# A change to a kernel

A Trainium2 kernel in raw Bass. Each change is traced through the code before it is run; then its result is given, and at the end why.

## The inputs

From the reference program:

~~~python
kernel_name = 'mk_metaformer_d1_conv_nhwc256_r2_f0bee3'
~~~

The reference program's inputs, by name, type and shape:

~~~text
x: float32 [4, 56, 56, 128]
L0_conv_w_reduce: float32 [128, 32]
L0_conv_gamma: float32 [32]
L0_conv_beta: float32 [32]
L0_conv_mean: float32 [32]
L0_conv_var: float32 [32]
L0_conv_w_span: float32 [32, 784]
L0_conv_b_span: float32 [784]
L0_ffn_gate_w: float32 [128, 8]
L0_ffn_gate_b: float32 [8]
L0_ffn_W1: float32 [8, 128, 256]
L0_ffn_b1: float32 [8, 256]
L0_ffn_W2: float32 [8, 256, 128]
L0_ffn_b2: float32 [8, 128]
~~~

## The kernel

This version passes the check below. Parts that the changes do not touch are left out, as marked.

~~~python
from contextlib import ExitStack
import concourse.bass as bass
from concourse import mybir
F32 = mybir.dt.float32
F32R = mybir.dt.float32r
U32 = mybir.dt.uint32
I32 = mybir.dt.int32
ALU = mybir.AluOpType
ACT = mybir.ActivationFunctionType
AX = mybir.AxisListType
def metaformer_kernel(nc, x, w_reduce, gamma, beta, mean, var, w_span, b_span,
                      gate_w, gate_b, W1, b1, W2, b2, out):
    B, H, W, C = x.shape
    CR = w_reduce.shape[1]
    E = gate_w.shape[1]
    HID = W1.shape[2]
    K = 7
    G = w_span.shape[1] // (K * K)
    assert B == 4 and H == 56 and W == 56 and C == 128 and CR == 32 and HID == 256 and E == 8 and G == 16
    LN1_EPS, LN2_EPS, BN_EPS = 1e-6, 1e-5, 1e-3
    NC = H // 8
    PW = W // 8
    STRIPS = 4
    PATCHES = STRIPS * B * PW
    WIN = 14 * 8
    T = 2 * W
    COLS = STRIPS * B
    QUADS = 4
    STEPS = STRIPS * QUADS
    UNITS = H // 4
    KR = 3 * CR + 2
    IMG = 57 + WIN
    GSLOTS = 6
    POS = 16
# ... lines 35 to 39 left out
    ROW = HID + HID + 2 + C
    SLOTS = NT + 1
    LAST = NC - 1
    UNIT = [(g, e) for g in range(4) for e in range(E)]
    BIAS_AT = 4
    BEATS = 16 * QUADS
# ... lines 46 to 61 left out
    MIX_LAG = 3
    def rows_moved(o, span):
        lo, hi = span
        if not lo <= o < hi:
            return range(0)
        return range(part(o - lo, hi - lo, 2 * COLS), part(o - lo + 1, hi - lo, 2 * COLS))
# ... lines 68 to 70 left out
    with ctx:
# ... lines 72 to 75 left out
        def sem(name):
            return ctx.enter_context(nc.semaphore(name))
        xpad = nc.dram_tensor("xpad", [2, 14, ROWS, B * PW * 64], F32, kind="Internal").ap()
# ... lines 79 to 81 left out
        before = sb("before", [T, T])
# ... lines 83 to 93 left out
        wk = sb("wk", [KR, G * IMG], F32R)
# ... lines 95 to 123 left out
        kb_all = sb("kb", [128, GSLOTS * POS * PATCHES])
        kb = kb_all[0:WIN, :]
        win = [sb(f"win{i}", [WIN, HALF]) for i in range(WSLOTS)]
# ... lines 127 to 166 left out
        kg = ctx.enter_context(nc.psum_tensor("kg", [128, 1024], F32))
        kg_bank = [kg[:, 0:512], kg[:, 512:1024]]
# ... lines 169 to 171 left out
        hy_bank = [bank("hy0"), bank("hy1"), bank("hy2")]
# ... lines 173 to 178 left out
        const_loaded = sem("const_loaded")
# ... lines 180 to 184 left out
        rows_zero = sem("rows_zero")
        x_loaded = [sem(f"x_loaded{i}") for i in range(4)]
        xn_out = [[sem(f"xn_out{h}_{i}") for i in range(4)] for h in range(2)]
        win_loaded = [sem(f"win_loaded{i}") for i in range(WSLOTS)]
        t_loaded = [sem(f"t_loaded{i}") for i in range(3)]
        out_stored = [sem(f"out_stored{i}") for i in range(3)]
        xin_loaded = [sem(f"xin_loaded{i}") for i in range(2)]
        y_stored = [sem(f"y_stored{i}") for i in range(2)]
        scattered = sem("scattered")
        got_row = [sem(f"got_row{i}") for i in range(8)]
        ln1_step = sem("ln1_step")
        ve1_ready = sem("ve1_ready")
        pow1_done = sem("pow1_done")
        rstd1_ready = sem("rstd1_ready")
        xn_ready = sem("xn_ready")
        ln2_step = sem("ln2_step")
        ve2_ready = sem("ve2_ready")
        pow2_done = sem("pow2_done")
        rstd2_ready = sem("rstd2_ready")
        tn_ready = sem("tn_ready")
        xt_done = sem("xt_done")
        xnT_ready = sem("xnT_ready")
        feat_done = sem("feat_done")
        feat_read = sem("feat_read")
# ... lines 209 to 214 stand in the diff
        t_added = sem("t_added")
        tnt_done = sem("tnt_done")
        tnT_ready = sem("tnT_ready")
        gate_done = sem("gate_done")
        logits_read = sem("logits_read")
        max_ready = sem("max_ready")
        ex_ready = sem("ex_ready")
        soft_step = sem("soft_step")
        rank_done = sem("rank_done")
        rank_read = sem("rank_read")
        pos_ready = sem("pos_ready")
        xt_pairs = sem("xt_pairs")
        xT_ready = sem("xT_ready")
        weights_in = sem("weights_in")
        h_done = sem("h_done")
        gelu_done = sem("gelu_done")
        y_done = sem("y_done")
        y_out = sem("y_out")
        mixed = sem("mixed")
        blocks_zero = sem("blocks_zero")
        blocks_loaded = sem("blocks_loaded")
        dense_gates = sem("dense_gates")
        gates_turned = sem("gates_turned")
        gates_T_ready = sem("gates_T_ready")
# ... lines 239 to 247 left out
        wk_raw = kb[0:KR, 0:G * K * K]
        wk_hi = kb[0:KR, G * K * K:2 * G * K * K]
        block = ctx.enter_context(nc.Block())
        def cols(tile, lo, count):
            return tile[:, lo * C:(lo + count) * C].rearrange("p (k c) -> p k c", c=C)
        def by_col(tile):
            return tile[:, :].rearrange("p (k e) -> p k e", e=E)
        def h_at(i):
            return hy_bank[i % 3]
        def turned_at(i):
            return hy_bank[i % 3][:, HID:2 * HID]
        def y_at(i):
            return hy_bank[i % 3][:, HID:HID + C]
# ... lines 261 to 273 left out
        def dense_h_bank(u, f):
            return (kg_bank[f], (e_bank, back)[f])[u % 2]
        def expert_cols(e, lo, count):
            return table[:, e * ROW + lo:e * ROW + lo + count]
# ... lines 278 to 281 left out
        def unit_cols(u, lo, count):
            return unit_rows(u)[:, lo * C:(lo + count) * C].rearrange("p (k c) -> p k c", c=C)
# ... lines 284 to 294 left out
        def zero_borders(eng, half, sides=(0, 1)):
            if half == 0 and 0 in sides:
                for row in (0, ROWS - 3):
                    eng.dma_start(xpad[:, :, row:row + 3, :].rearrange("h j r f -> (h j) r f"),
                                  zeros[0:28, 0:B * PW * 64].unsqueeze(1).to_broadcast([28, 3, B * PW * 64])) \
                        .then_inc(zeros_out[0], 16)
            for side in sides:
                pw, j0 = ((0, 0), (PW - 1, 11))[side]
                for j in range(j0, j0 + 3):
                    to = xpad[half, j, 3:3 + H, :].rearrange("r (b p c) -> r b p c", b=B, p=PW)[:, :, pw, :]
                    eng.dma_start(to, zeros[0:H, 0:B * 64].rearrange("p (b c) -> p b c", b=B)) \
                        .then_inc(zeros_out[half], 16)
        @block.sync
        def _(sp):
            def load_x(u):
                if u >= 4:
                    old = u - 4 if u < 6 else u - 2
                    sp.wait_ge(xt_done, 2 * (old + 1))
                    for half in range(2):
                        xn_written(sp, old, half)
                for hh in range(2):
                    for r in range(2):
                        row = 4 * u + 2 * hh + r
                        sp.dma_start(unit_cols(u, 4 * r, 4)[hh * W:(hh + 1) * W],
                                     x[:, row, :, :].rearrange("b w c -> w b c")).then_inc(x_loaded[u % 4], 16)
            def put_xn(u, halves=(0, 1)):
                sp.wait_ge(xn_ready, u + 1)
                for half in halves:
                    for hh in range(2):
                        for pw in range(PW):
                            w0, w1 = max(0, 8 * pw - 3), min(W, 8 * pw + 11)
                            row = 4 * u + 2 * hh + 3
                            j0 = w0 + 3 - 8 * pw
                            to = xpad[half, j0:j0 + w1 - w0, row:row + 2, :]
                            to = to.rearrange("j r (b p c) -> j (r b) p c", b=B, p=PW)[:, :, pw, :]
                            sp.dma_start(to, unit_cols(u, 0, 8)[hh * W + w0:hh * W + w1, :, half * 64:half * 64 + 64]) \
                                .then_inc(xn_out[half][u % 4], 16)
            def load_window(n, half, s):
                k = window_no(n, half, s)
                old = k - WSLOTS
                if old >= 0:
                    n0, m = divmod(old, 8)
                    sp.wait_ge(main_done, STEPS * n0 + 8 * (m // 4) + 4 + m % 4 + 1)
                last = min(UNITS - 1, (4 * n + s + 2) // 2)
                for u in (last - 1, last):
                    if u >= 0:
                        xn_written(sp, u, half)
                if n == 0:
                    for h in range(half + 1):
                        sp.wait_ge(zeros_out[h], 16 * ZEROS[h])
                row = 8 * n + 2 * s
                sp.dma_start(win[k % WSLOTS][:, :],
                             xpad[half, :, row:row + 8, :].rearrange("j r f -> j (r f)")) \
                    .then_inc(win_loaded[k % WSLOTS], 16)
            def load_t(n):
                if n >= 3:
                    sp.wait_ge(out_stored[n % 3], 16 * 8 * (n // 3))
                if n == 2:
                    sp.wait_ge(xt_done, 2 * 4)
                    for u in (2, 3):
                        for half in range(2):
                            xn_written(sp, u, half)
                for a in range(2):
                    for s in range(STRIPS):
                        sp.dma_start(cols(t_row[n % 3], 4 * s, 4)[a * W:(a + 1) * W],
                                     x[:, 8 * n + 2 * s + a, :, :].rearrange("b w c -> w b c")) \
                            .then_inc(t_loaded[n % 3], 16)
            def store_strip(n, s):
                for a in range(2):
                    sp.dma_start(out[:, 8 * n + 2 * s + a, :, :].rearrange("b w c -> w b c"),
                                 cols(t_row[n % 3], 4 * s, 4)[a * W:(a + 1) * W]).then_inc(out_stored[n % 3], 16)
            def store_out(n):
                sp.wait_ge(mixed, 2 * COLS * (n + 1))
                for s in range(STRIPS):
                    store_strip(n, s)
            def load_rows(n, g):
                k = GROUPS * n + g
                if g == 0:
                    sp.wait_ge(scattered, 16 * 2 * COLS * (n + 1))
                if k >= 2:
                    n0, g0 = divmod(k - 2, GROUPS)
                    sp.wait_ge(xt_pairs, PAIRS * n0 + min(PAIRS, 2 * g0 + 2))
                have = min(4, NT - 4 * g)
                sp.dma_start(xin[k % 2][:, 0:have * C].rearrange("p (i c) -> p i c", c=C),
                             xrows[n % 2][4 * g * 128:(4 * g + have) * 128, :].rearrange("(i p) c -> p i c", p=128)) \
                    .then_inc(xin_loaded[k % 2], 16)
            def store_rows(n, g):
                k = GROUPS * n + g
                have = min(4, NT - 4 * g)
                sp.wait_ge(y_out, NT * n + 4 * g + have)
                sp.dma_start(yrows[n % 2][4 * g * 128:(4 * g + have) * 128, :].rearrange("(i p) c -> p i c", p=128),
                             yo[k % 2][:, 0:have * C].rearrange("p (i c) -> p i c", c=C)).then_inc(y_stored[k % 2], 16)
            def zero_rows():
                for i in range(2):
                    rows = xrows[i].rearrange("(p k) c -> p (k c)", p=T)
                    for lo in range(0, XROWS // T, COLS):
                        hi = min(XROWS // T, lo + COLS)
                        sp.dma_start(rows[:, lo * C:hi * C], zeros[:, 0:(hi - lo) * C]).then_inc(rows_zero, 16)
            def load_experts(part_):
                tab = table[:, :].rearrange("p (e k) -> p e k", e=E)
                if part_ == 0:
                    sp.dma_start(tab[:, :, 0:HID], W1.rearrange("e d h -> d e h")).then_inc(expert_loaded, 16)
                elif part_ <= 2:
                    f = part_ - 1
                    sp.dma_start(tab[:, :, HID + f * C:HID + (f + 1) * C],
                                 W2[:, f * 128:(f + 1) * 128, :].rearrange("e p c -> p e c")).then_inc(expert_loaded, 16)
                else:
                    sp.dma_start(tab[:, :, 2 * HID + 2:ROW], b2.partition_broadcast(128)).then_inc(expert_loaded, 16)
                    with nc.allow_non_contiguous_dma(reason="2048 bias values, once"):
                        for f in range(2):
                            sp.dma_start(tab[:, :, 2 * HID + f],
                                         b1[:, f * 128:(f + 1) * 128].rearrange("e p -> p e")).then_inc(expert_loaded, 16)
            load_x(0)
            load_x(1)
            sp.dma_start(wred3[:, :].rearrange("p (a d) -> p a d", a=3),
                         w_reduce.unsqueeze(1).to_broadcast([128, 3, CR])).then_inc(const_loaded, 16)
            for a in range(3):
                sp.dma_start(wk_raw[a * CR:(a + 1) * CR, :], w_span).then_inc(span_loaded, 16)
            sp.dma_start(wk_raw[3 * CR:KR, :], b_span.partition_broadcast(2)).then_inc(span_loaded, 16)
            load_x(2)
            load_x(3)
            sp.wait_ge(zeros_set, 1)
            zero_borders(sp, 0, (1,))
            put_xn(0, (0,))
            put_xn(1, (0,))
# ... lines 420 to 439 stand in the diff
                    if o == 21 and 2 * n + 4 < UNITS:
                        load_x(2 * n + 4)
                    if o == 24 and n + 1 < NC:
                        load_window(n + 1, 0, 0)
                    if n == 0 and o in (26, 30, 34, 38):
                        load_experts((o - 26) // 4)
                    if n == 0 and o == 27:
                        zero_rows()
                    if o == 45 and 2 * n + 4 < UNITS:
                        put_xn(2 * n + 4)
                    if o == 39 and 2 * n + 5 < UNITS:
                        load_x(2 * n + 5)
                    if o in (50, 52, 54) and n + 1 < NC:
                        load_window(n + 1, 0, (o - 48) // 2)
                if o == START - 2 and 0 <= n - 1 < LAST:
                    load_rows(n - 1, 0)
                    load_rows(n - 1, 1)
                if visit(beat):
                    m, i = visit(beat)
                    if i % 4 == 1 and i // 4 + 2 < GROUPS:
                        load_rows(m, i // 4 + 2)
                    if i % 4 == 1 and i > 4:
                        store_rows(m, i // 4 - 1)
                    if i == SLOTS - 1:
                        store_rows(m, GROUPS - 1)
                if o == 2 and 0 <= n - 3 < NC:
                    store_out(n - 3)
                if o == 3 and 0 < n < NC:
                    load_t(n)
                if n == NC and o == 0:
                    sp.wait_ge(blocks_zero, 1)
                    for k in range(4):
                        sp.dma_start(b2_blocks[E * k:E * k + E, k * C:(k + 1) * C], b2).then_inc(blocks_loaded, 16)
            for g in range(4):
                if g == 2:
                    store_out(LAST - 1)
                sp.wait_ge(dense_added, E * (g + 1))
                sp.wait_ge(bias_added, g + 1)
                store_strip(LAST, g)
            for i in range(3):
                sp.wait_ge(out_stored[i], 16 * 8 * len(range(i, NC, 3)))
        @block.gpsimd
        def _(pool):
# ... lines 483 to 504 left out
            def rstd1(u):
# ... lines 506 to 508 left out
                elif u >= 2:
# ... lines 510 to 534 left out
            def keep_pace(beat):
                Q, j = divmod(beat, 16)
                if j % 2 and Q + 1 < QUADS * NC:
                    pool.wait_ge(kg_done, 16 * (Q + 1) + j + 1)
# ... lines 539 to 557 left out
            for beat in range(BEATS * (NC + 1)):
                n, o = divmod(beat, BEATS)
                if n == NC and o == 0:
                    pool.wait_ge(main_done, STEPS * NC)
# ... lines 562 to 567 left out
                if n < NC and o in (53, 57):
# ... lines 569 to 572 left out
                if n < NC:
                    if o == 33 and 2 * n + 4 < UNITS:
                        rstd1(2 * n + 4)
                    if o == 48 and 2 * n + 5 < UNITS:
                        rstd1(2 * n + 5)
        @block.scalar
        def _(act):
# ... lines 580 to 583 left out
            def apply1(u, lo=0, hi=8):
                if lo == 0:
                    act.wait_ge(rstd1_ready, u + 1)
                rs, nb = (rs2, nb2) if early_set2(u) else (rs1, nb1)
                for k in range(lo, hi):
                    ins = act.activation(unit_cols(u, k, 1)[:, 0, :], unit_cols(u, k, 1)[:, 0, :], ACT.Identity,
                                         bias=nb[:, k:k + 1], scale=rs[:, k:k + 1])
                if hi == 8:
                    ins.then_inc(xn_ready, 1)
            def take_xnT(k):
# ... lines 594 to 598 left out
                elif k >= 2:
                    act.wait_ge(feat_done, k - 1)
                act.activation(xnT_at(k)[:, :], feat_bank(k)[:, 0:4 * T], ACT.Copy).then_inc(xnT_ready, 1)
            def features(k):
# ... lines 603 to 605 left out
                if n >= 2:
                    act.wait_ge(kg_done, 64 * (n - 1))
                if k >= 4:
                    act.wait_ge(feat_ready, k)
                elif k >= 2:
                    act.wait_ge(feat_ready, k - 1)
                at = slice((u % 2) * 8 * T + r * 4 * T, (u % 2) * 8 * T + (r + 1) * 4 * T)
                act.activation(rT[n % 2][0:3 * CR, at], feat_bank(k)[0:3 * CR, 0:4 * T], ACT.Relu,
# ... lines 614 to 616 left out
            def take_kernels(Q, p):
                g = 4 * Q + p // 2
                act.wait_ge(kg_done, 16 * Q + 2 * p + 2)
                if g >= GSLOTS:
                    act.wait_ge(main_done, 4 * ((g - GSLOTS) // 4 + 1))
                lo = ((g % GSLOTS) * POS + 8 * (p % 2)) * PATCHES
                act.activation(kb[:, lo:lo + 8 * PATCHES].rearrange("p (h k) -> p h k", h=2),
                               kg[0:WIN, :].rearrange("p (h k) -> p h k", h=2)[:, :, 0:4 * PATCHES], ACT.Copy) \
                    .then_inc(kb_act, 1)
            def apply2(n, g):
# ... lines 627 to 634 left out
                for k in range(4 * g, 4 * g + 4):
                    ins = act.activation(tn[:, k * C:(k + 1) * C], t_row[n % 3][:, k * C:(k + 1) * C], ACT.Identity,
                                         bias=nb2[:, k - 8 * hf:k - 8 * hf + 1], scale=rs2[:, k - 8 * hf:k - 8 * hf + 1])
                ins.then_inc(tn_ready, 1)
            def take_tnT(n, g):
                k = 4 * n + g
                act.wait_ge(tnt_done, k + 1)
                if g == 0:
                    done = min(4 * n + 8, 2 * UNITS)
# ... lines 644 to 652 left out
            def take_pair(n, p):
# ... lines 654 to 658 left out
                at = turned_at(2 * p - 2 if p else SLOTS - 1)
                act.activation(xT_at(p)[:, 0:have * 128], at[:, 0:have * 128], ACT.Copy).then_inc(xT_ready, 1)
            def gelus(n, i):
# ... lines 662 to 664 left out
                    act.wait_ge(y_done, m - 1)
                for f in range(2):
                    ins = act.activation(hT_at(n, i)[:, f * 128:(f + 1) * 128], h_at(i)[:, f * 128:(f + 1) * 128], ACT.Gelu,
                                         bias=staged_at(n, i)[:, 2 * HID + f:2 * HID + f + 1])
                ins.then_inc(gelu_done, 1)
            def expert_visit(n, i):
                if i < NT:
                    gelus(n, i)
                if pair_turned(n, i):
                    take_pair(*pair_turned(n, i))
            act.wait_ge(zeros_set, 1)
            zero_borders(act, 0, (0,))
            act.wait_ge(pool_const, 1)
            act.activation(xnT[:, 0:1], minus_half[:, 0:1], ACT.Copy)
            apply1(0)
            apply1(1)
            take_xnT(0)
            take_xnT(1)
            act.wait_ge(bn_ready, 2)
            features(0)
            apply1(2, 0, 4)
            take_xnT(2)
            features(1)
            apply1(2, 4, 8)
# ... lines 689 to 695 stand in the diff
                Q, j = divmod(beat, 16)
                live = n < NC
                if live and Q + 1 < QUADS * NC and j % 2:
                    take_kernels(Q + 1, j // 2)
                if beat == BEATS + START - 1:
                    take_pair(0, 0)
                if visit(beat):
                    expert_visit(*visit(beat))
                if live:
                    for k in range(4):
                        if o == TURN[k] and 2 * n + 2 + k // 2 < UNITS:
                            take_xnT(2 * (2 * n + 2) + k)
                        if o == REDUCE[k] and 2 * n + 2 + k // 2 < UNITS:
                            features(2 * (2 * n + 2) + k)
                    if o in (1, 3, 5, 7) and 2 * n + 3 < UNITS:
                        apply1(2 * n + 3, o - 1, o + 1)
                    if o in (37, 39, 41, 43) and 2 * n + 4 < UNITS:
                        apply1(2 * n + 4, o - 37, o - 35)
                    if o in (57, 59):
                        take_tnT(n, (o - 57) // 2)
                    if o in (55, 56):
                        apply2(n, o - 55)
                    if o in (60, 61):
                        apply2(n, o - 58)
                    if o == 62:
                        take_tnT(n, 2)
                if 0 <= n - 1 < NC:
# ... lines 723 to 726 left out
            act.wait_ge(main_done, STEPS * NC)
            for u, (g, e) in enumerate(UNIT):
# ... lines 729 to 731 left out
                for f in range(2):
                    ins = act.activation(dense_hT[u % 2][:, f * 4 * T:(f + 1) * 4 * T], dense_h_bank(u, f)[:, 0:4 * T],
                                         ACT.Gelu, bias=expert_cols(e, 2 * HID + f, 1))
                ins.then_inc(dense_gelu, 1)
        @block.vector
        def _(dve):
            def moments(src, st, both_, diff, nm, vi, sq, ve, eps, count, step, ready, parts):
                if 0 in parts:
                    for k in range(8):
                        ins = dve.bn_stats(st[:, 6 * k:6 * k + 6], src[:, k, :])
                    ins.then_inc(step, 1)
# ... lines 743 to 756 left out
            def moments1(u, parts=(0, 1)):
                if 0 in parts:
                    dve.wait_ge(x_loaded[u % 4], 64 * (u // 4 + 1))
                if u >= 4:
                    dve.wait_ge(rstd1_ready, u)
                elif u >= 2:
                    dve.wait_ge(rstd1_ready, u - 1)
                tiles = (st2, both2, diff2, nm2, vi2, sq2, ve2) if early_set2(u) else (st1, both1, diff1, nm1, vi1, sq1, ve1)
                moments(unit_cols(u, 0, 8), *tiles, LN1_EPS, u, ln1_step, ve1_ready, parts)
            def moments2(v, parts):
                n, hf = divmod(v, 2)
                dve.wait_ge(t_added, 2 * (QUADS * n + 3) + hf + 1)
                if v:
                    dve.wait_ge(rstd2_ready, v)
                else:
                    dve.wait_ge(rstd1_ready, 4)
                moments(cols(t_row[n % 3], 8 * hf, 8), st2, both2, diff2, nm2, vi2, sq2, ve2, LN2_EPS, v, ln2_step,
                        ve2_ready, parts)
            def take_conv(t):
                Q = t // STRIPS
                turn = 2 if Q % 3 == 1 else 0
                dve.wait_ge(main_done, t + 1)
                if t >= 2:
                    dve.wait_ge(back_done, t - 1)
                nc.vector.tensor_tensor(conv[t % 2][:, :].rearrange("p (g k) -> p g k", g=4),
# ... lines 782 to 787 stand in the diff
                if q == 0 and hf == 0:
                    dve.wait_ge(t_loaded[n % 3], 16 * 8 * (n // 3 + 1))
                to = cols(t_row[n % 3], 8 * hf, 8)[:, :, 32 * q:32 * q + 32]
                nc.vector.tensor_tensor(to, to, back[0:T, hf * 256:hf * 256 + 256].rearrange("p (k c) -> p k c", c=32),
                                        ALU.add).then_inc(t_added, 1)
            def feat_lo(k):
                dve.wait_ge(feat_read, 2 * k + 2)
                u, r = divmod(k, 2)
                at = slice((u % 2) * 8 * T + r * 4 * T, (u % 2) * 8 * T + (r + 1) * 4 * T)
                low = rT[(u // 2) % 2][2 * CR:3 * CR, at]
                nc.vector.tensor_tensor(low, r_lin_at(k)[2 * CR:3 * CR, :], low.bitcast(F32), ALU.subtract) \
                    .then_inc(feat_ready, 1)
            def logits(v):
                n, hf = divmod(v, 2)
                dve.wait_ge(gate_done, 2 * v + 2)
                nc.vector.tensor_tensor(by_col(lg)[:, 8 * hf:8 * hf + 8, :],
                                        misc[0:T, 448:512].rearrange("p (k e) -> p k e", e=E),
                                        gate_bias[:, :].unsqueeze(1).to_broadcast([T, 8, E]), ALU.add) \
                    .then_inc(logits_read, 1)
            def spread(tile):
                return tile[:, :].unsqueeze(2).to_broadcast([T, COLS, E])
            def by_expert(tile):
                return tile[:, :].rearrange("p (e k) -> p e k", e=E)
            ramp_b = ramp[:, :].unsqueeze(1).to_broadcast([T, COLS, E])
            def soft_max(n):
# ... lines 813 to 865 left out
            def dense_add(u):
# ... lines 867 to 874 left out
                for k in range(4):
                    c = 4 * g + k
                    to = t_row[LAST % 3][:, c * C:(c + 1) * C]
                    ins = dve.scalar_tensor_tensor(out=to, in0=hy_bank[u % 3][0:T, k * C:(k + 1) * C],
                                                   scalar=ex2[:, c * E + e:c * E + e + 1], in1=to,
                                                   op0=ALU.mult, op1=ALU.add)
                ins.then_inc(dense_added, 1)
            def add_bias(g):
                dve.wait_ge(dense_bias, g + 1)
                dve.wait_ge(dense_added, E * g + BIAS_AT + 1)
                to = t_row[LAST % 3][:, 4 * g * C:4 * (g + 1) * C]
                nc.vector.tensor_tensor(to, to, misc[0:T, 0:4 * C], ALU.add).then_inc(bias_added, 1)
# ... lines 887 to 939 left out
            def stage(n, i):
# ... lines 941 to 945 left out
                at = dve.value_load(te[n % 2][0:1, i:i + 1], min_val=0, max_val=(E - 1) * ROW)
                dve.tensor_copy(staged_at(n, i)[:, :], table[:, bass.ds(at, ROW)]).then_inc(weights_in, 1)
            def put_y(n, i):
# ... lines 949 to 953 left out
                at = slice((i % 4) * C, (i % 4 + 1) * C)
                nc.vector.tensor_tensor(yo[g % 2][:, at], y_at(i), staged_at(n, i)[:, 2 * HID + 2:ROW], ALU.add) \
                    .then_inc(y_out, 1)
            def mix(n, i):
# ... lines 958 to 964 left out
                to = t_row[n % 3][:, c * C:(c + 1) * C]
                dve.scalar_tensor_tensor(out=to, in0=got[:, (i % 8) * C:(i % 8 + 1) * C],
                                         scalar=wt[n % 2][:, k * COLS + c:k * COLS + c + 1], in1=to,
# ... lines 968 to 976 left out
            dve.memset(wk[:, :].bitcast(F32), 0.0).then_inc(wk_zero, 1)
# ... lines 978 to 990 left out
            dve.wait_ge(wk_zero, 1)
            image = wk[:, :].rearrange("p (g m) -> p g m", g=G)[:, :, 57:57 + 56]
            image = image.rearrange("p g (j i) -> p g i j", i=8)[:, :, 0:K, :]
            raw = wk_raw.rearrange("p (g i j) -> p g i j", g=G, i=K)
            hi = wk_hi.rearrange("p (g i j) -> p g i j", g=G, i=K)
            dve.tensor_copy(lo_rows[:, :], ident[0:KR, KR - 1:KR]).then_inc(wk_step, 1)
            for g in range(G):
                ins = dve.tensor_copy(image[:, g], raw[:, g])
            ins.then_inc(wk_step, 1)
            dve.tensor_reduce(group_mask[:, 0:4], ident[:, :].rearrange("p (b g c) -> p g b c", b=4, g=4),
                              AX.XY, ALU.add).then_inc(wk_step, 1)
            dve.wait_ge(wk_step, 3)
            dve.tensor_copy(group_mask[:, 4:6], group_mask[:, 0:2])
            dve.memset(lo_rows[CR:2 * CR, :], 1.0).then_inc(wk_step, 1)
            dve.wait_ge(wk_step, 4)
            for g in range(G):
                ins = dve.tensor_scalar(hi[:, g], image[:, g].bitcast(F32), lo_rows[:, 0:1], None, ALU.mult)
            ins.then_inc(wk_step, 1)
            feat_lo(0)
            dve.wait_ge(wk_step, 5)
            for g in range(G):
                ins = nc.vector.tensor_tensor(image[:, g], raw[:, g], hi[:, g], ALU.subtract)
            ins.then_inc(wk_step, 1)
            feat_lo(1)
# ... lines 1015 to 1020 stand in the diff
                live = n < NC
                if beat == BEATS + START - 2:
                    dve.wait_ge(expert_loaded, 16 * 6)
                    for i in range(4):
                        stage(0, i)
                if j == 0 and visit(beat):
                    expert_visit(*visit(beat))
                if live and j in ((12, 14) if o < 16 else (4, 8)):
                    add_back(Q, int(j in (8, 14)))
                if live and j in (0, 2, 4, 6):
                    take_conv(4 * Q + j // 2)
                if j and visit(beat):
                    expert_visit(*visit(beat))
                if live:
                    for k in range(4):
                        if o == REDUCE[k] + 2 and 2 * n + 2 + k // 2 < UNITS:
                            feat_lo(2 * (2 * n + 2) + k)
                    if o in (26, 27) and 2 * n + 4 < UNITS:
                        moments1(2 * n + 4, (o - 26,))
                    if o in (45, 46) and 2 * n + 5 < UNITS:
                        moments1(2 * n + 5, (o - 45,))
                    if o in (52, 53):
                        moments2(2 * n, (o - 52,))
                    if o in (56, 57):
# ... lines 1045 to 1047 left out
                if 0 <= n - 1 < NC:
# ... lines 1049 to 1069 left out
                m, at = divmod(beat - MIX_LAG, BEATS)
                if 0 <= m - 2 < LAST - 1:
                    for i in rows_moved(at, GATHER):
# ... lines 1073 to 1083 left out
        def _(pe):
            row_ident = ident[0:T, 0:T]
            count = {"reduce": 0, "half": 0, "rank": 0}
            def misc_free():
                if count["reduce"]:
                    pe.wait_ge(feat_read, 2 * count["reduce"])
                if count["half"]:
                    pe.wait_ge(logits_read, count["half"])
                if count["rank"]:
                    pe.wait_ge(rank_read, count["rank"])
            def turn_xn(k):
                u, r = divmod(k, 2)
                pe.wait_ge(xn_ready, u + 1)
                if k >= 4:
                    misc_free()
                elif k >= 2:
                    pe.wait_ge(feat_read, 2 * (k - 1))
                for i in range(4):
                    mm = pe.transpose(feat_bank(k)[:, i * T:(i + 1) * T], unit_cols(u, 4 * r + i, 1)[:, 0, :], row_ident)
                mm.then_inc(xt_done, 1)
            def reduce_channels(k):
                pe.wait_ge(xnT_ready, k + 1)
                pe.matmul(feat_bank(k)[0:3 * CR, 0:4 * T], wred3[:, :], xnT_at(k)[:, :], start=True, stop=True).then_inc(feat_done, 1)
                count["reduce"] += 1
            def kernels(Q, j):
                n, q = divmod(Q, QUADS)
                pair = 8 * Q + j // 2
# ... lines 1111 to 1122 stand in the diff
                n, o = divmod(t, STEPS)
# ... lines 1124 to 1130 stand in the diff
                if t:
                    pe.wait_ge(conv_ready, t)
            def apply(t, pw):
                n, o = divmod(t, STEPS)
                Q, s = divmod(t, STRIPS)
                q = Q % QUADS
                w = win[window_no(n, q // 2, s) % WSLOTS]
                first = (4 * Q) % GSLOTS
                for b in range(B):
                    p = (s // 2) * 56 + b * 14 + (s % 2) * 7 + pw
                    if Q % 3 == 1:
                        rhs = kb[:, :].rearrange("p (o g i k) -> p o g i k", o=3, g=2, i=POS)[:, 0:3:2, :, :, p]
                        rhs = rhs.rearrange("p o g i -> p o (g i)")
                    else:
                        rhs = kb[:, first * POS * PATCHES:(first + 4) * POS * PATCHES]
                        rhs = rhs.rearrange("p (i k) -> p i k", k=PATCHES)[:, :, p]
                    to = e_bank[32 * b:32 * b + 32, 0:4 * T]
                    to = to.rearrange("p (g a w c) -> p g a w c", g=4, a=2, c=8)[:, :, :, pw, :]
                    at = (b * PW + pw) * 64 + (q % 2) * 32
                    mm = pe.matmul(to, w[:, at:at + 32], rhs, start=True, stop=True, skip_group_check=True)
                if pw == PW - 1:
                    mm.then_inc(main_done, 1)
            def turn_back(t):
                Q, s = divmod(t, STRIPS)
                pe.wait_ge(conv_ready, t + 1)
                if s == 0 and Q:
                    pe.wait_ge(t_added, 2 * Q)
                if s == 2 and Q % QUADS:
                    pe.wait_ge(t_added, 2 * Q + 1)
                for x_ in range(4):
                    mm = pe.matmul(back[0:T, s * 128:(s + 1) * 128], conv[t % 2][:, x_ * T:(x_ + 1) * T], ident[:, :],
                                   is_transpose=True, start=(x_ == 0), stop=(x_ == 3), skip_group_check=True)
                mm.then_inc(back_done, 1)
            def turn_tn(n, g):
                k = 4 * n + g
                pe.wait_ge(tn_ready, 4 * n + g + 1)
                misc_free()
                if k:
                    pe.wait_ge(tnT_ready, k)
                if g % 2:
                    pe.wait_ge(gate_done, k)
                for i in range(4):
                    mm = pe.transpose(misc[:, i * T:(i + 1) * T], tn[:, (4 * g + i) * C:(4 * g + i + 1) * C], row_ident)
# ... lines 1174 to 1179 stand in the diff
                    mm = pe.matmul(misc[0:T, at:at + E], tnT_at(n, g)[:, i * T:(i + 1) * T], gate_sb[:, :],
                                   start=True, stop=True, skip_group_check=True)
                mm.then_inc(gate_done, 1)
                if g % 2:
                    count["half"] += 1
            def rank(n):
                pe.wait_ge(soft_step, SOFT * n + 18)
                misc_free()
                last = cum[:, COLS - 1:E * COLS:COLS]
                pe.matmul(misc[0:T, 448:456], before[:, :], last, start=True, stop=True, skip_group_check=True)
                pe.matmul(misc[0:T, 456:464], ones[:, :], last, start=True, stop=True, skip_group_check=True) \
                    .then_inc(rank_done, 1)
                count["rank"] += 1
            def bank_free(n, i):
                if bank_read(n, i) > 0:
                    pe.wait_ge(y_out, bank_read(n, i))
            def turn_pair(n, p, i):
                k = GROUPS * n + p // 2
                pe.wait_ge(xin_loaded[k % 2], 16 * (k // 2 + 1))
                if PAIRS * n + p:
                    pe.wait_ge(xT_ready, PAIRS * n + p)
                for h in range(min(2, NT - 2 * p)):
                    at = (2 * (p % 2) + h) * C
                    mm = pe.transpose(turned_at(i)[:, h * 128:(h + 1) * 128], xin[k % 2][:, at:at + C], ident[:, :])
                mm.then_inc(xt_pairs, 1)
            def first_product(n, i):
# ... lines 1206 to 1208 left out
                at = (i % 2) * 128
                for f in range(2):
                    mm = pe.matmul(h_at(i)[:, f * 128:(f + 1) * 128], staged_at(n, i)[:, f * 128:(f + 1) * 128],
                                   xT_at(i // 2)[:, at:at + 128], start=True, stop=True, skip_group_check=True)
                mm.then_inc(h_done, 1)
            def second_product(n, i):
# ... lines 1215 to 1218 left out
                for f in range(2):
                    mm = pe.matmul(y_at(i), hT_at(n, i)[:, f * 128:(f + 1) * 128],
                                   staged_at(n, i)[:, HID + f * C:HID + (f + 1) * C], start=(f == 0), stop=(f == 1),
                                   skip_group_check=True)
                mm.then_inc(y_done, 1)
            def expert_visit(n, i):
                bank_free(n, i)
                if i < NT:
                    if pair_turned(n, i):
                        turn_pair(*pair_turned(n, i), i)
                    first_product(n, i)
                if i:
                    second_product(n, i - 1)
                if i == NT and pair_turned(n, i):
                    turn_pair(*pair_turned(n, i), i)
            pe.wait_ge(pool_const, CONST)
            pe.wait_ge(const_loaded, 16)
            turn_xn(0)
            turn_xn(1)
            reduce_channels(0)
            reduce_channels(1)
            turn_xn(2)
            reduce_channels(2)
            turn_xn(3)
            reduce_channels(3)
# ... lines 1244 to 1250 stand in the diff
                live = n < NC
                more = Q + 1 < QUADS * NC
                if j == 0 and visit(beat):
                    expert_visit(*visit(beat))
                if live:
                    if j in (2, 4, 6, 8):
                        turn_back(4 * Q + j // 2 - 1)
                    if j < 8 and j % 2 == 0:
                        apply_wait(4 * Q + j // 2)
                        for pw in range(PW):
                            apply(4 * Q + j // 2, pw)
                    if more and j % 2:
                        kernels(Q + 1, j - 1)
                        kernels(Q + 1, j)
                if beat == BEATS + START - 1:
                    turn_pair(0, 0, SLOTS - 1)
                if j and visit(beat):
                    expert_visit(*visit(beat))
                if live:
                    for k in range(4):
                        if o == TURN[k] and 2 * n + 2 + k // 2 < UNITS:
                            turn_xn(2 * (2 * n + 2) + k)
                        if o == REDUCE[k] and 2 * n + 2 + k // 2 < UNITS:
                            reduce_channels(2 * (2 * n + 2) + k)
# ... lines 1275 to 1283 left out
                if 0 <= n - 1 < NC:
# ... lines 1285 to 1291 left out
            def turn_gates():
                pe.wait_ge(dense_gates, 1)
                misc_free()
                for g in range(4):
                    mm = pe.transpose(misc[0:4 * E, g * T:(g + 1) * T], ex2[:, 4 * g * E:4 * (g + 1) * E], row_ident)
                mm.then_inc(gates_turned, 1)
            def dense_first(u):
                g, e = UNIT[u]
                if u >= 2:
                    pe.wait_ge(dense_gelu, u - 1)
                for f in range(2):
                    mm = pe.matmul(dense_h_bank(u, f)[:, 0:4 * T], expert_cols(e, f * 128, 128), tnT_at(LAST, g)[:, :],
                                   start=True, stop=True, skip_group_check=True)
                mm.then_inc(dense_h, 1)
            def dense_second(u):
                e = UNIT[u][1]
                pe.wait_ge(dense_gelu, u + 1)
                if u >= 3:
                    pe.wait_ge(dense_added, u - 2)
                for k in range(4):
                    for f in range(2):
                        at = f * 4 * T + k * T
                        mm = pe.matmul(hy_bank[u % 3][0:T, k * C:(k + 1) * C], dense_hT[u % 2][:, at:at + T],
                                       expert_cols(e, HID + f * C, C), start=(f == 0), stop=(f == 1),
                                       skip_group_check=True)
                mm.then_inc(dense_y, 1)
            def bias_product(g):
                if g == 0:
                    pe.wait_ge(blocks_loaded, 16 * 4)
                    pe.wait_ge(gates_T_ready, 1)
                else:
                    pe.wait_ge(bias_added, g)
                pe.matmul(misc[0:T, 0:4 * C], gates_T[:, g * T:(g + 1) * T], b2_blocks[:, :],
                          start=True, stop=True, skip_group_check=True).then_inc(dense_bias, 1)
            pe.wait_ge(tnT_ready, 4 * NC)
            pe.wait_ge(kb_act, 8 * QUADS * NC)
            pe.wait_ge(conv_ready, STEPS * NC)
            pe.wait_ge(t_added, 2 * QUADS * NC)
            pe.wait_ge(y_out, NT * LAST)
            for u in range(len(UNIT)):
                dense_first(u)
                if u:
                    dense_second(u - 1)
                if u == 1:
                    turn_gates()
                if UNIT[u][1] == BIAS_AT:
                    bias_product(UNIT[u][0])
            dense_second(len(UNIT) - 1)
_INS = ['x', 'L0_conv_w_reduce', 'L0_conv_gamma', 'L0_conv_beta', 'L0_conv_mean', 'L0_conv_var', 'L0_conv_w_span',
        'L0_conv_b_span', 'L0_ffn_gate_w', 'L0_ffn_gate_b', 'L0_ffn_W1', 'L0_ffn_b1', 'L0_ffn_W2', 'L0_ffn_b2']
_OUTS = [((4, 56, 56, 128), 'float32')]
def kernel(**inputs):
    import numpy as _np
    import concourse.bacc as _bacc
    from concourse import mybir as _mybir
    from concourse.bass_utils import run_bass_kernel_spmd as _run
    nc = _bacc.Bacc("TRN2", target_bir_lowering=False, num_devices=1)
    arrays, args = {}, []
    for name in _INS:
        a = _np.ascontiguousarray(inputs[name])
        arrays[f"in_{name}_dram"] = a
        args.append(nc.dram_tensor(f"in_{name}_dram", a.shape, _mybir.dt.from_np(a.dtype), kind="ExternalInput").ap())
    for i, (shape, dtype) in enumerate(_OUTS):
        dt = _mybir.dt.from_np(_np.dtype(dtype))
# ... lines 1356 to 1360 left out
~~~

## The check

Each version is built for the chip and then run in the instruction-level simulator with its race detector on. The run must end, and the outputs must be finite and agree with the reference within bounds. A version can fail by a data race, a semaphore race, a deadlock, NaN or inf, wrong values, a read of memory that it has not written, or a refusal by the build. The simulator fills memory that was never written with NaN and refuses most reads of bytes that still belong to an earlier tile.

## Change 1, to the kernel above

~~~diff
--- before.py
+++ after.py
@@ -209,6 +209,7 @@
         feat_ready = sem("feat_ready")
         kg_done = sem("kg_done")
         kb_act = sem("kb_act")
+        kb_dve = sem("kb_dve")
         main_done = sem("main_done")
         conv_ready = sem("conv_ready")
         back_done = sem("back_done")
@@ -420,20 +421,21 @@
             load_window(0, 0, 0)
             load_window(0, 0, 1)
             put_xn(2, (0,))
+            zero_borders(sp, 1)
             load_window(0, 0, 2)
             load_window(0, 0, 3)
+            put_xn(0, (1,))
+            put_xn(1, (1,))
             load_t(0)
+            put_xn(2, (1,))
             sp.dma_start(gate_sb[:, :], gate_w).then_inc(const_loaded, 16)
             sp.dma_start(gate_bias[:, :], gate_b.partition_broadcast(T)).then_inc(const_loaded, 16)
-            zero_borders(sp, 1)
-            for u in range(3):
-                put_xn(u, (1,))
             for beat in range(BEATS * (NC + 1)):
                 n, o = divmod(beat, BEATS)
                 if n < NC:
                     if o == 0:
                         load_window(n, 1, 0)
-                    if o == 8 and 2 * n + 3 < UNITS:
+                    if o == (8 if n else 23) and 2 * n + 3 < UNITS:
                         put_xn(2 * n + 3)
                     if o in (18, 20, 22):
                         load_window(n, 1, (o - 16) // 2)
@@ -689,7 +691,7 @@
             take_xnT(3)
             features(2)
             features(3)
-            for p in range(8):
+            for p in range(0, 8, 2):
                 take_kernels(0, p)
             for beat in range(BEATS * (NC + 1)):
                 n, o = divmod(beat, BEATS)
@@ -782,6 +784,12 @@
                                         e_bank[:, 0:4 * T].rearrange("p (g k) -> p g k", g=4),
                                         group_mask[:, turn:turn + 4].unsqueeze(2).to_broadcast([128, 4, T]),
                                         ALU.mult).then_inc(conv_ready, 1)
+            def take_kernels(p):
+                dve.wait_ge(kg_done, 2 * p + 2)
+                for h in range(2):
+                    lo = ((p // 2) * POS + 8 * (p % 2) + 4 * h) * PATCHES
+                    ins = dve.tensor_copy(kb[:, lo:lo + 4 * PATCHES], hy_bank[h][0:WIN, 0:4 * PATCHES])
+                ins.then_inc(kb_dve, 1)
             def add_back(Q, hf):
                 n, q = divmod(Q, QUADS)
                 dve.wait_ge(back_done, 4 * Q + (2 * hf + 2 if q else 4))
@@ -1015,6 +1023,8 @@
             feat_lo(2)
             feat_lo(3)
             moments1(3)
+            for p in range(1, 8, 2):
+                take_kernels(p)
             for beat in range(BEATS * (NC + 1)):
                 n, o = divmod(beat, BEATS)
                 Q, j = divmod(beat, 16)
@@ -1111,12 +1121,15 @@
                 g, a, b4 = 4 * q + j // 4, (j // 2) % 2, 4 * (j % 2)
                 if j == 0 and q == 0:
                     pe.wait_ge(feat_ready, 4 * n + 4)
-                if j % 2 == 0 and pair:
-                    pe.wait_ge(kb_act, pair)
+                if j % 2 == 0 and Q:
+                    pe.wait_ge(kb_act, pair - 4)
+                elif j % 2 == 0 and pair >= 2:
+                    pe.wait_ge(kb_dve if pair % 2 else kb_act, pair // 2)
+                to = hy_bank[j % 2] if Q == 0 and pair % 2 else kg_bank[j % 2]
                 r = rT[n % 2][:, :].rearrange("p (u r k b) -> p u r k b", u=2, r=2, b=8)[:, :, a, :, :]
                 for i in range(4):
                     at = g * IMG + 57 - 8 * (b4 + i) - a
-                    mm = pe.matmul(kg_bank[j % 2][0:WIN, i * PATCHES:(i + 1) * PATCHES], wk[:, at:at + WIN],
+                    mm = pe.matmul(to[0:WIN, i * PATCHES:(i + 1) * PATCHES], wk[:, at:at + WIN],
                                    r[:, :, :, b4 + i], start=True, stop=True, skip_group_check=True)
                 mm.then_inc(kg_done, 1)
             def apply_wait(t):
@@ -1124,7 +1137,9 @@
                 Q, s = divmod(t, STRIPS)
                 q = Q % QUADS
                 if s == 0:
-                    pe.wait_ge(kb_act, 8 * (Q + 1))
+                    pe.wait_ge(kb_act, 8 * (Q + 1) - 4)
+                    if Q == 0:
+                        pe.wait_ge(kb_dve, 4)
                 k = window_no(n, q // 2, s)
                 if q % 2 == 0:
                     pe.wait_ge(win_loaded[k % WSLOTS], 16 * (k // WSLOTS + 1))
@@ -1174,6 +1189,8 @@
                 mm.then_inc(tnt_done, 1)
             def gate(n, g):
                 k = 4 * n + g
+                if k == 0:
+                    pe.wait_ge(const_loaded, 16 * 3)
                 pe.wait_ge(tnT_ready, k + 1)
                 for i in range(4):
                     at = 448 + ((g % 2) * 4 + i) * E
@@ -1244,7 +1261,6 @@
             pe.wait_ge(wk_step, 6)
             for j in range(16):
                 kernels(0, j)
-            pe.wait_ge(const_loaded, 16 * 3)
             for beat in range(BEATS * (NC + 1)):
                 n, o = divmod(beat, BEATS)
                 Q, j = divmod(beat, 16)
~~~

### Trace

1. The diff, hunk by hunk.
- Semaphores: adds `kb_dve`.
- sync: `zero_borders(sp, 1)` and the half-1 `put_xn` calls for units 0 to 2 move earlier, before the two gate loads; for n = 0, `put_xn(3)` moves from o = 8 to o = 23. Touches `xpad`, `zeros_out`, `xn_out`, `const_loaded`.
- scalar: the opening `take_kernels(0, p)` runs for p = 0, 2, 4, 6 only; touches `kb`, `kg`, `kb_act`.
- vector: new `take_kernels(p)`, called for p = 1, 3, 5, 7 after `moments1(3)`; reads `hy_bank[0]` and `hy_bank[1]`, writes `kb`, increments `kb_dve`.
- tensor, `kernels`: new waits, and odd pairs of Q = 0 go to `hy_bank`.
- tensor, `apply_wait`: the `kb_act` target falls by 4; a `kb_dve` wait is added for Q = 0.
- tensor, `gate`: `const_loaded` 48 is awaited at k = 0; the same wait before the beat loop goes away.

2. Sync order. Could a half-1 border zero overwrite half-1 data? `zero_borders` writes rows 0 to 2 and ROWS-3 onwards, and j positions 0 to 2 at pw = 0 and 11 to 13 at pw = 6. `put_xn` at pw = 0 has w0 = 0, hence j0 = 3; at pw = 6 it has w0 = 45, w1 = 56, hence j 0 to 10. Rows start at 3. The regions are disjoint, so DMA completion order between them is immaterial. `load_window` for n = 0 still waits `zeros_out[h]` at `16 * ZEROS[h]`, and the number of these DMAs has not changed.

3. `put_xn(3)` at o = 23. Does any earlier sync item wait on unit 3? In chunk 0, `load_window(0, 1, s)` uses `last = (s + 2) // 2`, at most 2 for s = 3, so units up to 2, whose half-1 stores are issued before the loop. `load_x(4)` at o = 21 has old = 0 and needs unit 0. `load_window(1, 0, 0)` at o = 24 has last = 3, after o = 23. `load_t(2)` needs units 2 and 3, much later. No sync item waits on a later one of its own queue here.

4. `const_loaded`. Could the gate loads meet the early `pe.wait_ge(const_loaded, 16)`? They are issued after `put_xn(2, (0,))`, which waits `xn_ready` 3. That comes from `apply1(2, 4, 8)`, behind `features(0)` on the scalar queue, which follows `reduce_channels(0)`, itself behind the wait at 16. The increments stay ordered after that wait. The first read of `gate_sb` is `gate(0, 0)`, with k = 0, where 48 is awaited; `gate_bias` is read by `logits` after `gate_done` 2. Both reads are closed by the new line.

5. `kernels(0, j)` by hand. Pair 0 writes kg banks 0 and 1; pair 1 writes hy0 and hy1, with no prior taker. Pair 2 waits `kb_act` 1, the take of pair 0. Pair 3 waits `kb_dve` 1, the take of pair 1. Pair 4 waits `kb_act` 2, pair 5 `kb_dve` 2, pair 6 `kb_act` 3, pair 7 `kb_dve` 3. Each bank is rewritten only after its own reader has finished. The Trainium skill's PSUM page calls concurrent access by two engines to one bank and quadrant a collision; these waits keep the engines apart.

6. Do hy0 and hy1 hold something else at that time? The lines with `feat_bank` are left out. Even if it used a hy bank, j = 0 waits `feat_ready` 4, which follows `feat_lo(3)`, and that waits `feat_read` 8, so all four early features have been read. Expert products on the hy banks come in later beats, after `apply_wait(0)` has waited `kb_dve` 4.

7. The vector copy. For p = 1, lo = (0 + 8 + 4h) * 112, so h = 0 covers columns 896 to 1343 and h = 1 covers 1344 to 1791; scalar's p = 0 covers 0 to 895. The same layout as the scalar version, bank h holding 448 columns. PSUM fp32 into SBUF is legal for VectorE. `kb` overlays `wk_raw` and `wk_hi` (1568 columns); their last readers end with `wk_step` 6, which the tensor engine awaits before `kernels(0, 0)`, and `kg_done` 4 follows. The overlay is ordered.

8. Does the vector queue block in `take_kernels(7)`? It waits `kg_done` 16, produced by the tensor queue after `wk_step` 6 and `feat_ready` 4, both earlier on the vector queue. Progress needs `kb_act` 1 to 3 from scalar takes of p = 0, 2, 4, whose `kg_done` targets 2, 6, 10 are reachable. It does not lock up.

9. Steady state. At Q = 1, j = 0, pair = 8: the wait is `kb_act` 4, the four takes of Q = 0, covering pair 6 in kg. Pair 9 waits 5, the take of pair 8. A middle trip, Q = 13, j = 4: pair = 106, wait 102 = 4 + 98, pairs 8 to 105 taken. `apply_wait` at Q = 0 waits 4, at Q = 27 waits 8 * 28 - 4 = 220. All reachable.

10. Total of `kb_act`. Which printed waits still use the old count? H = 56 gives NC = 7, so QUADS * NC = 28. The scalar loop runs `take_kernels(Q + 1, j // 2)` on odd j while `Q + 1 < QUADS * NC`: 27 values of Q + 1, eight takes each, 216 increments. The opening loop now gives 4 instead of 8. The total is 220, where before it was 224. The tensor tail keeps `pe.wait_ge(kb_act, 8 * QUADS * NC)`, which asks for 224. This line is not in the diff. The vector takes increment `kb_dve`, not `kb_act`, so nothing printed supplies the missing four.

11. What follows the stall: the tensor queue never reaches `dense_first(0)`, so `dense_h` never rises, scalar never produces `dense_gelu`, vector never produces `dense_added`, and sync sits at `sp.wait_ge(dense_added, E * (g + 1))` for g = 0. The run cannot end. The left-out scalar lines (723-726 among them) are not seen; the printed `take_kernels` is the printed source of `kb_act`, and the old exact total of 224 leaves no spare increments to expect.

12. Weighing. The early overlap of hy banks, `kb` and `xpad` is ordered by the waits traced. The one fault found is certain on every schedule: a final target of 224 against 220 increments. The forecast is a hang at the entry to the dense tail, with tensor waiting on `kb_act` for ever.

Verdict before the run: it deadlocks (chance of passing: 3 in 100).

### Result

The version deadlocked.

~~~text
DeadlockException: Deadlock detected!
simulate(): machine quiescent with 14 timeline(s) still parked — deadlock:
  Core 0: PE is stuck at I-20307 (EventSemaphore, just before kernel.py:1319): kb_act (Sem166) is 220 and must be >= 224. Everything found on this core that adds to it has run; ACT I-5075 (Activation, kernel.py:625) is the last in program order.
  Core 0: PL is stuck at I-2710 (RegisterMove, just before kernel.py:551): mixed (Sem189) is 160 and must be >= 161. DVE I-11165 (TensorScalarPtr, kernel.py:974) would add 1, but comes 28 inst
~~~

## Trying a fix

Step 10 found this fault: `kb_act` ends at 4 + 27 * 8 = 220, the value the message gives, while the tensor tail's unchanged `pe.wait_ge(kb_act, 8 * QUADS * NC)` asks for 224. That target must drop by the four takes now counted on `kb_dve`.

~~~diff
--- before.py
+++ after.py
@@ -1341,5 +1341,5 @@
                           start=True, stop=True, skip_group_check=True).then_inc(dense_bias, 1)
             pe.wait_ge(tnT_ready, 4 * NC)
-            pe.wait_ge(kb_act, 8 * QUADS * NC)
+            pe.wait_ge(kb_act, 8 * QUADS * NC - 4)
             pe.wait_ge(conv_ready, STEPS * NC)
             pe.wait_ge(t_added, 2 * QUADS * NC)
~~~

The new target, 220, equals the total that the message shows and still names the last scalar take, so `kg` is read out before `dense_first` writes it. The vector takes are already covered by `kb_dve` 4 in `apply_wait(0)`. The other printed `kb_act` waits carry the offset. The remaining risk is a fault in the tail hidden by the stall, or an early use of `hy_bank` in lines left out; a pass is likely. Chance of passing: 93 in 100.

The patched version passed the check.

The pass confirms that the tail's target was the fault and that the stall hid no second one that this check finds; the patched version was not run on a chip. The patch cures the fault: the wait still asks for the last scalar take, adds no order and gives up no part of the change. The printed code shows no other place to mend. The early hunks passed together and were not tested singly.

## Why change 1 failed

The rule is code arithmetic: a wait above the sum of all increments never passes. Before the change the opening scalar loop made all eight takes, so the tail's target equalled the semaphore's total exactly, with nothing to spare. The Trainium skill's hang page lists unsatisfiable semaphore waits as a cause of hangs, so a chip would hang too (not run).

The trace in hindsight. The forecast of a hang was right. Step 10 decided it, and its arithmetic gives exactly the message's numbers. Step 11 follows the stall into the dense tail; the message adds a Pool wait on `mixed` that the step did not name. Step 4 rests partly on the left-out waits in `features`, and step 6 on the left-out `feat_bank` and `visit`. The patched version, which differs from the failing one in one line, settles under this check the doubts in steps 2 to 9 about `xpad` order, gate loads, hy banks and the `kb` overlay.

To carry over. When a change moves some of a semaphore's increments to another semaphore, recount its total and check every wait on it, including final waits far from the edited loops.
